# A change to a kernel

A Trainium2 kernel in raw Bass. Each change is traced through the code before it is run; then its result is given, and at the end why.

## The inputs

From the reference program:

~~~python
kernel_name = 'mk_adaln_d2_jaxref_r8_4f6504'
~~~

The reference program's inputs, by name, type and shape:

~~~text
L0_attn_x: float32 [1, 2048, 256]
L0_attn_wq: float32 [256, 256]
L0_attn_wk: float32 [256, 256]
L0_attn_wv: float32 [256, 256]
L0_attn_wo: float32 [256, 256]
L0_ffn_W: float32 [256, 256]
L0_ffn_bias: float32 [256]
L0_ffn_rw1: float32 [64, 256]
L0_ffn_rb1: float32 [64]
L0_ffn_rw2: float32 [32, 64]
L0_ffn_rb2: float32 [32]
L0_ffn_A: float32 [16, 16, 256]
L0_ffn_B: float32 [16, 256, 16]
L0_ffn_gates: float32 [16]
L0_c: float32 [1, 256]
L0_wmod: float32 [256, 1536]
L1_attn_slope_rate: float32 [16, 1, 1]
L1_attn_Wqkv: float32 [6144, 256]
L1_attn_Wg: float32 [2048, 256]
L1_attn_norm_w: float32 [2048]
L1_attn_Wo: float32 [256, 2048]
L1_ffn_W_up: float32 [1024, 256]
L1_ffn_W_gate: float32 [1024, 256]
L1_ffn_W_down: float32 [256, 1024]
L1_c: float32 [1, 256]
L1_wmod: float32 [256, 1536]
~~~

## The kernel

This version passes the check below. Parts that the changes do not touch are left out, as marked.

~~~python
from contextlib import ExitStack
import concourse.bass as bass
from concourse import mybir
F32 = mybir.dt.float32
F32R = mybir.dt.float32r
BF16 = mybir.dt.bfloat16
U32 = mybir.dt.uint32
ALU = mybir.AluOpType
ACT = mybir.ActivationFunctionType
AX = mybir.AxisListType
P = 128
S = 2048
D = 256
KD = D // P
TILES = S // P
GT = 4
GROUPS = TILES // GT
GN = GT * P
LN_EPS = 1e-5
H0, DK = 16, 16
HG = 4
# ... lines 22 to 26 left out
RHID, EXPERTS = 64, 16
# ... lines 28 to 33 left out
class Stage:
    def __init__(self, nc, ctx, stage, *names):
        self.nc = nc
        self.made = {n: ctx.enter_context(nc.semaphore(f"{stage}_{n}")) for n in names}
    def __getitem__(self, name):
        return self.made[name]
    def clear(self):
        for s in self.made.values():
            self.nc.gpsimd.sem_clear(s)
        self.nc.all_engine_barrier()
class Chain:
    def __init__(self, eng, sem):
        self.eng, self.sem, self.n = eng, sem, 0
    def did(self, ins):
        ins.then_inc(self.sem, 1)
        self.n += 1
    def settle(self):
        self.eng.wait_ge(self.sem, self.n)
    def link(self, ins):
        self.did(ins)
        self.settle()
# ... lines 55 to 58 left out
LN_SEMS = ("ln_stats", "ln_std", "ln_xn", "ln_tr", "ln_ha", "ln_hv", "ln_hi", "ln_lo", "vec")
class Norm:
    def __init__(self, nc, ctx, name, ident, eps, banks):
        sb = lambda n, s: ctx.enter_context(nc.sbuf_tensor(f"{name}_{n}", s, F32))
# ... lines 63 to 67 left out
        self.ident, self.eps, self.banks = ident, eps, banks
    def vector(self, nc, v, chain, sem, x4):
        self.moments(nc, v, chain, sem, x4)
        self.normalize(nc, v, chain, sem, x4)
    def moments(self, nc, v, chain, sem, x4):
        for t in range(GT):
            chain.did(nc.vector.bn_stats(self.stats[:, t, :], x4[:, t, :]))
        chain.settle()
        for t in range(GT):
            last = nc.vector.bn_aggr(self.mv[:, t, :], self.stats[:, t, :])
        last.then_inc(sem["ln_stats"], 1)
    def normalize(self, nc, v, chain, sem, x4):
        v.wait_ge(sem["ln_std"], 1)
        chain.link(nc.vector.reciprocal(self.rstd[:], self.std[:]))
        for t in range(GT):
            last = nc.vector.tensor_scalar(self.xn[:, t, :], x4[:, t, :], self.mv[:, t, 0:1],
                                           self.rstd[:, t:t + 1], ALU.subtract, ALU.mult)
        last.then_inc(sem["ln_xn"], 1)
    def scalar_std(self, nc, a, sem):
        a.wait_ge(sem["ln_stats"], 1)
        nc.scalar.activation(self.std[:], self.mv[:, :, 1], ACT.Sqrt, bias=self.eps[:]).then_inc(sem["ln_std"], 1)
    def tensor(self, nc, pe, sem):
        pe.wait_ge(sem["ln_xn"], 1)
        for k in range(KD):
            for t in range(GT):
                last = nc.tensor.transpose(self.banks[k][:, t * P:(t + 1) * P],
                                           self.xn[:, t, k * P:(k + 1) * P], self.ident[:])
        last.then_inc(sem["ln_tr"], 1)
    def split(self, nc, a, v, sem, h, hi, lo):
        if a is not None:
            a.wait_ge(sem["ln_ha"], 1)
            nc.scalar.copy(hi[:, 0, :], h[:, 0, :]).then_inc(sem["ln_hi"], 1)
            a.wait_ge(sem["ln_hv"], 1)
            nc.scalar.copy(hi[:, 1, :], h[:, 1, :]).then_inc(sem["ln_hi"], 1)
        if v is not None:
            v.wait_ge(sem["ln_hv"], 1)
            for k in range(KD):
                v.wait_ge(sem["ln_hi"], k + 1)
                nc.vector.tensor_tensor(lo[:, k, :], h[:, k, :], hi[:, k, :].bitcast(F32),
                                        ALU.subtract).then_inc(sem["ln_lo"], 1)
    def modulate(self, nc, a, v, sem, hT, scale1, shift):
        if a is not None:
            a.wait_ge(sem["ln_tr"], 1)
            nc.scalar.activation(hT[:, 0, :], self.banks[0][:], ACT.Identity, bias=shift[:, 0:1],
                                 scale=scale1[:, 0:1]).then_inc(sem["ln_ha"], 1)
        if v is not None:
# ... lines 114 to 120 stand in the diff
        scT = sb("scT", [P, 2, KD])
# ... lines 122 to 181 stand in the diff
        sb = lambda n, s, dt=F32: c.enter_context(nc.sbuf_tensor(f"rf_{n}", s, dt))
        norm = Norm(nc, c, "rf", ident, eps, bank[0:2])
        hT = sb("hT", [P, KD, GN])
        wqk = sb("wqk", [P, KD, 2 * D])
        wv = sb("wv", [P, KD, D])
        cos = sb("cos", [P, TILES, DK])
        sin = sb("sin", [P, TILES, DK])
        straight = sb("straight", [P, 2, 2 * D])
        crossed = sb("crossed", [P, 2, 2 * D])
# ... lines 191 to 203 stand in the diff
                sp.dma_start(wqk[:], ins["wqk"]).then_inc(sem["load"], 16)
                sp.dma_start(wv[:], ins["wv"]).then_inc(sem["load"], 16)
# ... lines 206 to 284 stand in the diff
    maxima = [(s, piece) for s, (_, cq) in enumerate(steps) for piece in pieces(cq)]
    exps = [(s, kb, h) for s, (_, cq) in enumerate(steps) for kb in range(GT * (cq + 1)) for h in range(HG)]
    pe = dve = act = 0.0
    reduced, exped = [], []
    parts, rows = {}, {}
    m = e = shifted = 0
    while e < len(exps):
        s, kb, h = exps[e]
        if shifted < len(steps) and shifted <= s + 1 and parts.get(shifted, 1e9) <= max(pe, act if shifted > s else 0):
            order.append(("shift", shifted))
            pe += 0.3
            act = max(act, pe) + 2.0
            rows[shifted] = act
            shifted += 1
            continue
        can_m = m < len(maxima) and maxima[m][0] <= s + 3
        can_e = s in rows and (rows[s] <= pe or not can_m)
        if not can_e and not can_m:
            pe = max(pe, parts[shifted])
            continue
        at_m = max(pe, reduced[m - 3] if m >= 3 else 0.0)
        at_e = max(pe, exped[e - 3] if e >= 3 else 0.0)
        if can_m and (not can_e or (at_m <= at_e + 0.3 and dve <= act)):
            step, piece = maxima[m]
            order.append(("max", step, piece))
            pe = at_m + piece[4] / 2400
            dve = max(dve, pe + 0.1) + piece[4] / 960 + 0.07
            reduced.append(dve)
            m += 1
            if m == len(maxima) or maxima[m][0] != step:
                dve += 0.15
                parts[step] = dve + 1.5
        else:
            w = GN - max(0, kb - GT * steps[s][1]) * P
            order.append(("exp", s, kb, h))
            pe = max(at_e, rows[s]) + w / 2400
# ... lines 321 to 323 left out
            if h == HG - 1:
                pe = max(pe, exped[e - HG - 1] if e > HG else 0.0) + 0.85 * w / GN
                if kb == 1 and s:
                    order.append(("turn", s - 1))
                    pe, dve, act = pe + 0.25, dve + 0.5, act + 0.5
    return steps, order + [("turn", len(steps) - 1)]
# ... lines 330 to 332 left out
def rope_attention(nc, bank, v_all, attn, ident, parts_dram, ins):
    steps, order = attention_order()
    with ExitStack() as c:
        sb = lambda n, s, dt=F32: c.enter_context(nc.sbuf_tensor(f"ra_{n}", s, dt))
# ... lines 337 to 349 left out
        sem = Stage(nc, c, "ra", "load", "next", "vg", "pm", "red", "neg", "mp", "trm", "shift", "sc", "exp",
                    "av", "avs", "trn", "norm", "vec", "pool")
        PM, ST, AV, TR = bank[0:3], bank[3:6], bank[6], bank[7]
# ... lines 353 to 358 left out
        def load_stacks(sp, gi, group, done):
            for side, dst, parts in ((0, qst, Q_PART), (1, kst, K_PART)):
                for j, which in enumerate(parts):
                    src = parts_dram[side, which, bass.ds(group * (HG * DK), HG * DK), :]
                    sp.dma_start(dst[j * DK:(j + 1) * DK, gi, :, :],
                                 src.rearrange("(h r) s -> r h s", r=DK)).then_inc(done, 16)
        with nc.Block() as block:
            @block.sync
            def _(sp):
                sp.dma_start(mask_f[:], ins["mask"]).then_inc(sem["load"], 16)
                load_stacks(sp, 0, 0, sem["next"])
                sp.wait_ge(sem["next"], LOADS)
            @block.vector
            def _(v):
                nc.vector.memset(kst[TERMS:P, 0], 1.0)
                nc.vector.memset(mp[:], 0.0)
                nc.vector.tensor_copy(identb[:], ident[:])
                v.wait_ge(sem["load"], 16)
                nc.vector.tensor_copy(mask[:], mask_f[:])
            @block.gpsimd
            def _(gp):
                chain = Chain(gp, sem["pool"])
                chain.link(nc.gpsimd.memset(kst[TERMS:P, 1], 1.0))
                chain.link(nc.gpsimd.memset(vg[:], 0.0))
                nc.gpsimd.memset(vg[:, :, :, :, DK:DK + 1], 1.0)
        sem.clear()
        with nc.Fori(0, HGROUPS // 2) as turn:
            with nc.Block() as block:
                @block.sync
                def _(sp):
                    load_stacks(sp, 1, turn * 2 + 1, sem["load"])
                    sp.wait_ge(sem["av"], first_block[last_of_first + 1])
                    load_stacks(sp, 0, 2 - turn * 2, sem["next"])
                    sp.wait_ge(sem["next"], LOADS)
                @block.gpsimd
                def _(gp):
                    chain = Chain(gp, sem["pool"])
                    for gi in range(2):
                        src = v_all[:, :, bass.ds((turn * 2 + gi) * (HG * DK), HG * DK)]
# ... lines 398 to 400 left out
                    for s in range(len(steps)):
                        gp.wait_ge(sem["neg"], s + 1)
# ... lines 403 to 406 left out
                        nc.gpsimd.tensor_tensor(to[:, :, 2], r, to[:, :, 1], ALU.subtract).then_inc(sem["mp"], 1)
                @block.vector
                def _(v):
                    chain = Chain(v, sem["vec"])
                    def normalize(s):
                        gi, cq = steps[s]
                        v.wait_ge(sem["trn"], s + 1)
                        tr = TR[:].rearrange("p (t h w) -> p t h w", t=GT, h=HG)
                        chain.link(nc.vector.reciprocal(rec[:], tr[:, :, :, DK]))
                        dst = attn[:, cq * GT:(cq + 1) * GT, bass.ds((turn * 2 + gi) * (HG * DK), HG * DK)]
                        nc.vector.tensor_tensor(dst.rearrange("p t (h d) -> p t h d", h=HG), tr[:, :, :, 0:DK],
                                                rec[:].unsqueeze(3).to_broadcast([P, GT, HG, DK]),
                                                ALU.mult).then_inc(sem["norm"], 1)
                    n, waiting = 0, None
                    for entry in order:
                        if entry[0] == "max":
# ... lines 423 to 431 left out
                            if waiting is not None and n >= waiting[1]:
                                normalize(waiting[0])
# ... lines 434 to 443 left out
                def _(a):
# ... lines 445 to 450 left out
                    for entry in order:
# ... lines 452 to 458 left out
                            last.then_inc(sem["shift"], 1)
                        if entry[0] == "exp":
# ... lines 461 to 467 left out
                            nc.scalar.activation(prob[:, b % 2, h, off:GN], ST[e % 3][:, off:GN], ACT.Exp,
                                                 scale=float(DK) ** -0.5).then_inc(sem["exp"], 1)
# ... lines 470 to 474 left out
                def _(pe):
# ... lines 476 to 490 left out
                    for entry in order:
                        s = entry[1]
                        gi, cq = steps[s]
                        if entry[0] == "max":
                            row, h, t, p, w = entry[2]
                            if n == first_piece[first_of_second]:
                                pe.wait_ge(sem["load"], LOADS)
# ... lines 498 to 507 left out
                        if entry[0] == "shift":
                            pe.wait_ge(sem["mp"], s + 1)
                            if turned:
                                pe.wait_ge(sem["norm"], turned)
                            for t in range(GT):
                                rows = mp[:, s, t * HG:(t + 1) * HG, :].rearrange("p h w -> p (h w)")
# ... lines 514 to 521 left out
                                pe.wait_ge(sem["shift"], s + 1)
# ... lines 523 to 540 left out
                            pe.wait_ge(sem["shift"], shifted)
                            if turned:
                                pe.wait_ge(sem["norm"], turned)
# ... lines 544 to 549 left out
def routed_ffn(nc, bank, x, attn, ident, eps, mods, gates, ins):
    with ExitStack() as c:
        sb = lambda n, s, dt=F32: c.enter_context(nc.sbuf_tensor(f"ff_{n}", s, dt))
        norm = Norm(nc, c, "ff", ident, eps, bank[0:2])
        hT = sb("hT", [P, KD, GN])
# ... lines 555 to 562 left out
        vrows = sb("rows", [1, 2, EXPERTS])
# ... lines 564 to 570 left out
        top = sb("top", [P, GT, 8])
# ... lines 572 to 579 left out
        sem = Stage(nc, c, "ff", *LN_SEMS, "wo", "load", "stage", "atr", "aT", "y", "h1", "sig", "r1", "logit",
                    "gap", "sm", "base", "wxa", "wtr", "wxaT", "xdone")
        loads = (("wbase", wbase), ("wexp", wexp), ("rw1", rw1), ("rw2", rw2), ("rb1", rb1),
                 ("rows", vrows), ("bias", bias), ("iota", iota))
        rows = lambda g: x[:, bass.ds(g * GT, GT), :]
# ... lines 585 to 615 left out
        factor, shift = mods[:, 0, 1, 1, :], mods[:, 0, 1, 0, :]
        with nc.Block() as block:
            @block.sync
            def _(sp):
                sp.dma_start(wo[:], ins["wo"]).then_inc(sem["wo"], 16)
                for name, dst in loads:
                    sp.dma_start(dst[:], ins[name]).then_inc(sem["load"], 16)
            @block.scalar
            def _(a):
                take_attention(a, 0)
                copy_attention(a)
                norm.scalar_std(nc, a, sem)
                norm.modulate(nc, a, None, sem, hT, factor, shift)
            @block.tensor
            def _(pe):
                turn_attention(pe)
                pe.wait_ge(sem["wo"], 16)
                project_out(pe)
                norm.tensor(nc, pe, sem)
            @block.vector
            def _(v):
                chain = Chain(v, sem["vec"])
                nc.vector.memset(ones[:], 1.0)
                add_attention(v, chain, 0)
                norm.normalize(nc, v, chain, sem, rows(0))
                norm.modulate(nc, None, v, sem, hT, factor, shift)
                v.wait_ge(sem["load"], 16 * len(loads))
                nc.vector.tensor_tensor(brow[:], vrows[:, 0, :], vrows[:, 1, :], ALU.add)
# ... lines 644 to 649 left out
        def turn(g, first=False, last=False):
            with nc.Block() as block:
# ... lines 652 to 669 left out
                def _(pe):
# ... lines 671 to 676 left out
                    for k in range(KD):
                        mm = nc.tensor.matmul(bank[2][0:RHID, :], rw1[:, k, :], hT[:, k, :],
# ... lines 679 to 686 left out
                    for t in range(GT):
                        to = bank[3][:, t * EXPERTS:(t + 1) * EXPERTS]
                        nc.tensor.matmul(to, r1[:, t * P:(t + 1) * P], rw2[:], start=True, stop=False)
                        mm = nc.tensor.matmul(to, ones[:], brow[:], start=False, stop=True)
# ... lines 691 to 696 left out
                    for k in range(KD):
                        for t in range(GT):
                            mm = nc.tensor.transpose(bank[2 + k][:, t * P:(t + 1) * P],
# ... lines 700 to 710 left out
                    chain = Chain(v, sem["vec"])
# ... lines 712 to 749 left out
        turn(0, first=True)
# ... lines 751 to 755 left out
            def _(v):
                finish(v, Chain(v, sem["vec"]), GROUPS - 1)
# ... lines 758 to 760 left out
        norm = Norm(nc, c, "df", ident, eps, bank[0:2])
        h = c.enter_context(nc.sbuf_tensor("df_h", [P, KD, GN], F32))
        sem = Stage(nc, c, "df", *LN_SEMS, "save")
# ... lines 764 to 767 left out
                def _(v):
                    norm.vector(nc, v, Chain(v, sem["vec"]), sem, x[:, bass.ds(g * GT, GT), :])
                    norm.modulate(nc, None, v, sem, h, mods[:, 1, 0, 1, :], mods[:, 1, 0, 0, :])
                    norm.split(nc, None, v, sem, h, hi, lo)
                @block.scalar
                def _(a):
                    norm.scalar_std(nc, a, sem)
                    norm.modulate(nc, a, None, sem, h, mods[:, 1, 0, 1, :], mods[:, 1, 0, 0, :])
                    norm.split(nc, a, None, sem, h, hi, lo)
                @block.tensor
                def _(pe):
                    norm.tensor(nc, pe, sem)
                @block.sync
                def _(sp):
                    sp.dma_start(x_dram[:, bass.ds(g * GT, GT), :], x[:, bass.ds(g * GT, GT), :])\
                      .then_inc(sem["save"], 16)
                    sp.wait_ge(sem["save"], 16)
            sem.clear()
def decay_attention(nc, bank, x, hT, mods, ident, gates, x_dram, ins):
    with ExitStack() as c:
        sb = lambda n, s, dt=F32: c.enter_context(nc.sbuf_tensor(f"da_{n}", s, dt))
# ... lines 789 to 816 left out
        sem = Stage(nc, c, "da", "load", "next", "small", "sneg", "dec", "vec", "proj", "evac", "ktr",
                    "ktok", "qd", "dl", "st", "sc", "sm", "o", "oT", "sq", "ssum", "g", "og", "ogh", "ogl", "y", "yadd",
                    "ss", "rstd", "wh", "wl", "woh", "wol")
        PROJ, KTR, SC, DL, OB, YB = bank[0:2], bank[2], bank[3], bank[4], bank[5], bank[6:8]
# ... lines 821 to 841 left out
            def _(sp):
                sp.dma_start(nw[:], ins["nw"]).then_inc(sem["load"], 16)
                sp.dma_start(slope[:], ins["slope"]).then_inc(sem["load"], 16)
                sp.dma_start(steps[:], ins["steps"]).then_inc(sem["load"], 16)
                load_pair(sp, 0, sem["next"])
                sp.wait_ge(sem["load"], 48)
            @block.vector
            def _(ve):
                nc.vector.memset(yacc[:], 0.0)
                nc.vector.memset(state[:, 0, :], 0.0)
                nc.vector.memset(ones[:], 1.0)
                nc.vector.memset(reps[:], RMS_EPS)
                for part in (*wo, *ogs):
                    nc.vector.memset(part[:].bitcast(F32), 0.0)
            @block.scalar
            def _(a):
                a.wait_ge(sem["next"], 16)
                for kind in columns:
                    split_weights(kind, a=a)
            @block.gpsimd
            def _(gp):
                nc.gpsimd.memset(ssum[:], 0.0)
                for kind in columns:
                    split_weights(kind, gp=gp)
# ... lines 866 to 887 left out
        with nc.Fori(0, PAIRS) as pr:
            with nc.Block() as block:
                @block.sync
                def _(sp):
                    load_pair(sp, (pr + 1) % PAIRS, sem["next"])
                    sp.dma_start(wo_raw[:], ins["wo1"][bass.ds(pr, 1)].rearrange("o p k n -> (o p) k n"))\
                      .then_inc(sem["load"], 16)
                    sp.wait_ge(sem["next"], 16)
# ... lines 896 to 954 left out
                    a.wait_ge(sem["load"], 16)
# ... lines 956 to 958 left out
                def _(pe):
                    def project(item):
# ... lines 961 to 971 left out
                        else:
                            at = (column[kind] + h) * D1
# ... lines 974 to 1047 left out
                def _(gp):
                    nc.gpsimd.tensor_copy(small[:, :, 0], slope[:, bass.ds(pr * 2, 2)])
                    nc.gpsimd.tensor_copy(small[:, :, 1], nw[:, bass.ds(pr * 2, 2)]).then_inc(sem["small"], 1)
                    def decay_queries(h):
                        gp.wait_ge(sem["dec"], 1)
                        for j in range(GROUPS):
# ... lines 1054 to 1056 left out
                            at = slice(j * GN, (j + 1) * GN)
# ... lines 1058 to 1061 left out
                    def outs(h):
                        for j in range(GROUPS):
                            n = h * GROUPS + j
                            at = slice(j * GN, (j + 1) * GN)
# ... lines 1066 to 1083 left out
                def _(ve):
                    chain = Chain(ve, sem["vec"])
# ... lines 1086 to 1117 left out
                    def weigh_gate(h, j):
                        n = h * GROUPS + j
                        ve.wait_ge(sem["evac"], nth[("g", h, j)] + 1)
                        at = gT[:, n % 2, :]
# ... lines 1122 to 1145 left out
        with nc.Block() as block:
            @block.tensor
            def _(pe):
                for t in range(TILES):
                    last = nc.tensor.matmul(bank[0][:, t:t + 1], ssum[:, t * P:(t + 1) * P], ones[:], start=True, stop=True)
                last.then_inc(sem["ss"], 1)
                for _ in share(pe):
                    pass
            @block.sync
            def _(sp):
                sp.dma_start(v[:], x_dram).then_inc(sem["load"], 16)
            @block.scalar
            def _(a):
                a.wait_ge(sem["ss"], 1)
                nc.scalar.activation(rms[:, 0, :], bank[0][:, 0:TILES], ACT.Sqrt, bias=reps[:],
                                     scale=1.0 / F1).then_inc(sem["rstd"], 1)
            @block.vector
            def _(ve):
                chain = Chain(ve, sem["vec"])
# ... lines 1165 to 1173 left out
                ve.wait_ge(sem["load"], 16)
                nc.vector.tensor_tensor(x[:], yacc[:], v[:], ALU.add)
        sem.clear()
def ternary_ffn(nc, bank, x, ident, eps, mods, gates, ins, out):
    with ExitStack() as c:
        sb = lambda n, s, dt=F32: c.enter_context(nc.sbuf_tensor(f"tf_{n}", s, dt))
        norm = Norm(nc, c, "tf", ident, eps, bank[0:2])
        h = sb("h", [P, KD, GN])
        hT = [sb("hh", [P, KD, S], F32R), sb("hl", [P, KD, S], F32R)]
# ... lines 1183 to 1187 left out
        scale = sb("scale", [P, 3])
        half = sb("half", [P, 2, 3])
# ... lines 1190 to 1193 left out
        sem = Stage(nc, c, "tf", *LN_SEMS, "load", "load2", "load3", "abs", "sum", "half", "low", "up", "gate", "silu",
                    "hid", "hidh", "hidl", "down", "store", "xdone")
# ... lines 1196 to 1199 left out
        rows = lambda g: x[:, bass.ds(g * GT, GT), :]
        parts = lambda g: [part[:, :, bass.ds(g * GN, GN)] for part in hT]
        factor, shift = mods[:, 1, 1, 1, :], mods[:, 1, 1, 0, :]
        with nc.Block() as block:
            @block.sync
            def _(sp):
                for i, name in enumerate(("wup", "wgate", "wdown")):
                    sp.dma_start(raw[:, i, :], ins[name]).then_inc(sem[loaded[i]], 16)
            @block.scalar
            def _(a):
                norm.scalar_std(nc, a, sem)
                norm.modulate(nc, a, None, sem, h, factor, shift)
                norm.split(nc, a, None, sem, h, *parts(0))
            @block.vector
            def _(v):
                chain = Chain(v, sem["vec"])
                nc.vector.memset(ones[:], 1.0)
                norm.vector(nc, v, chain, sem, rows(0))
                for i in range(3):
                    v.wait_ge(sem[loaded[i]], 16)
                    nc.vector.tensor_reduce(asum[:, i:i + 1], raw[:, i, :], AX.X, ALU.add,
                                            apply_absolute_value=True).then_inc(sem["abs"], 1)
                    if i == 0:
                        norm.modulate(nc, None, v, sem, h, factor, shift)
                norm.split(nc, None, v, sem, h, *parts(0))
                v.wait_ge(sem["sum"], 1)
                chain.link(nc.vector.tensor_scalar(scale[:], bank[2][:, 0:3], 1.0 / (D * DE), 1e-8, ALU.mult, ALU.add))
                nc.vector.tensor_scalar(half[:, 0, :], scale[:], 0.5, None, ALU.mult).then_inc(sem["half"], 1)
                nc.vector.tensor_scalar(half[:, 1, :], scale[:], -0.5, None, ALU.mult).then_inc(sem["half"], 1)
                v.wait_ge(sem["half"], 2)
# ... lines 1230 to 1237 left out
            def _(gp):
                gp.wait_ge(sem["half"], 2)
                gp.wait_ge(sem["load3"], 16)
                nc.gpsimd.tensor_scalar(low[:, 2, :], raw[:, 2, :], half[:, 1, 2:3], None, ALU.is_lt)\
                  .then_inc(sem["low"], 1)
            @block.tensor
            def _(pe):
                norm.tensor(nc, pe, sem)
                pe.wait_ge(sem["abs"], 3)
                nc.tensor.matmul(bank[2][:, 0:3], ones[:], asum[:], start=True, stop=True).then_inc(sem["sum"], 1)
        sem.clear()
        def finish(v, chain, g):
# ... lines 1250 to 1255 left out
            nc.vector.tensor_tensor(rows(g), rows(g), upd[:], ALU.add).then_inc(sem["xdone"], 1)
        def store(sp, g):
            sp.wait_ge(sem["xdone"], 1)
            sp.dma_start(out[:, bass.ds(g * GT, GT), :], rows(g)).then_inc(sem["store"], 16)
            sp.wait_ge(sem["store"], 16)
        def turn(g, first=False, last=False):
            with nc.Block() as block:
                @block.tensor
                def _(pe):
                    high, low_ = parts(g)
                    for e in range(KE):
                        for w, banks, done, used in ((wu, bank[2:4], "up", "silu"), (wg, bank[4:6], "gate", "hid")):
                            if e >= 2:
                                pe.wait_ge(sem[used], e - 1)
                            for k in range(KD):
                                nc.tensor.matmul(banks[e % 2][:], w[:, k, e * P:(e + 1) * P], high[:, k, :],
                                                 start=(k == 0), stop=False)
                                mm = nc.tensor.matmul(banks[e % 2][:], w[:, k, e * P:(e + 1) * P], low_[:, k, :],
                                                      start=False, stop=(k == KD - 1))
                            mm.then_inc(sem[done], 1)
# ... lines 1276 to 1279 left out
                    for t in range(GT):
                        at = bank[6 + t // 2][:, (t % 2) * D:(t % 2 + 1) * D]
                        for e in range(KE):
# ... lines 1283 to 1285 left out
                            for part in hids:
                                mm = nc.tensor.matmul(at, part[:, e, t * P:(t + 1) * P], wd[:, e, :],
                                                      start=(e == 0 and part is hids[0]),
                                                      stop=(e == KE - 1 and part is hids[1]))
                    mm.then_inc(sem["down"], 1)
                @block.scalar
                def _(a):
                    for e in range(KE + 1):
                        if e < KE:
# ... lines 1295 to 1297 left out
                            nc.scalar.activation(act[:, e % 2, :], bank[2 + e % 2][:], ACT.Silu,
                                                 scale=scale[:, 0:1]).then_inc(sem["silu"], 1)
                        if e:
                            a.wait_ge(sem["hid"], e)
                            nc.scalar.copy(hids[0][:, e - 1, :], hid[:, (e - 1) % 2, :]).then_inc(sem["hidh"], 1)
                        if e == 1 and not last:
                            norm.scalar_std(nc, a, sem)
                        if e == 5 and not last:
                            norm.modulate(nc, a, None, sem, h, factor, shift)
                        if e == 6 and not last:
                            norm.split(nc, a, None, sem, h, *parts(g + 1))
                @block.gpsimd
                def _(gp):
                    for e in range(KE):
                        gp.wait_ge(sem["hidh"], e + 1)
                        nc.gpsimd.tensor_tensor(hids[1][:, e, :], hid[:, e % 2, :], hids[0][:, e, :].bitcast(F32),
                                                ALU.subtract).then_inc(sem["hidl"], 1)
                @block.vector
                def _(v):
                    chain = Chain(v, sem["vec"])
                    for e in range(KE):
                        v.wait_ge(sem["silu"], e + 1)
# ... lines 1320 to 1322 left out
                        nc.vector.scalar_tensor_tensor(hid[:, e % 2, :], bank[4 + e % 2][:], scale[:, 1:2],
                                                       act[:, e % 2, :], ALU.mult, ALU.mult).then_inc(sem["hid"], 1)
                        if e == 0 and not last:
                            norm.moments(nc, v, chain, sem, rows(g + 1))
                        if e == 1 and not last:
                            norm.normalize(nc, v, chain, sem, rows(g + 1))
                        if e == 2 and not first:
                            finish(v, chain, g - 1)
                        if e == 5 and not last:
                            norm.modulate(nc, None, v, sem, h, factor, shift)
                    if not last:
                        norm.split(nc, None, v, sem, h, *parts(g + 1))
                if not first:
                    @block.sync
                    def _(sp):
                        store(sp, g - 1)
            sem.clear()
        turn(0, first=True)
        with nc.Fori(1, GROUPS - 1) as g:
            turn(g)
        turn(GROUPS - 1, last=True)
        with nc.Block() as block:
            @block.vector
            def _(v):
                finish(v, Chain(v, sem["vec"]), GROUPS - 1)
            @block.sync
            def _(sp):
                store(sp, GROUPS - 1)
        sem.clear()
class Banks:
    def __init__(self, whole):
        self.whole = whole
        self.each = [whole[:, i, :] for i in range(8)]
    def __getitem__(self, i):
        return self.each[i]
def build(nc, ins, out, upto=99):
    parts_dram = nc.dram_tensor("qk_parts", [2, 3, D, S], BF16, kind="Internal").ap()
    x_dram = nc.dram_tensor("x_saved", [P, TILES, D], F32, kind="Internal").ap()
    with ExitStack() as ctx:
        sb = lambda n, s, dt=F32: ctx.enter_context(nc.sbuf_tensor(n, s, dt))
        bank = Banks(ctx.enter_context(nc.psum_tensor("psum", [P, 8, 512], F32)))
        x = sb("x", [P, TILES, D])
        ident = sb("ident", [P, P])
# ... lines 1366 to 1382 stand in the diff
                rope_front(nc, bank, x, v_all, ident, eps, mods, parts_dram, ins)
                rope_attention(nc, bank, v_all, attn, ident, parts_dram, ins)
            routed_ffn(nc, bank, x, attn, ident, eps, mods, gates, ins)
        with nc.sbuf_tensor("h1h", [P, KD, S], F32R) as high, nc.sbuf_tensor("h1l", [P, KD, S], F32R) as low:
            decay_front(nc, bank, x, (high, low), ident, eps, mods, x_dram)
            decay_attention(nc, bank, x, (high, low), mods, ident, gates, x_dram, ins)
        ternary_ffn(nc, bank, x, ident, eps, mods, gates, ins, out)
def lay_out(i, np):
    kp = lambda a: np.ascontiguousarray(a.reshape(-1, P, a.shape[-1]).transpose(1, 0, 2))
    o = {}
    o["x"] = i["L0_attn_x"].reshape(TILES, P, D).transpose(1, 0, 2)
    o["ident"] = np.eye(P, dtype=np.float32)
    for l in range(2):
        o[f"c{l}"] = i[f"L{l}_c"].reshape(KD, P).T
        o[f"wmod{l}"] = kp(i[f"L{l}_wmod"])
    o["wqk"] = kp(np.concatenate([i["L0_attn_wq"].T, i["L0_attn_wk"].T], axis=1))
    o["wv"] = kp(i["L0_attn_wv"].T)
    pos = np.arange(S, dtype=np.float32)[:, None]
    inv = np.float32(10000.0) ** (-(np.arange(0, DK, 2, dtype=np.float32) / np.float32(DK)))
    ang = (pos * inv.astype(np.float32)).astype(np.float32)
    cos, sin = np.cos(ang), np.sin(ang)
    cos = np.stack([cos, cos], -1).reshape(TILES, P, DK)
    sin = np.stack([-sin, sin], -1).reshape(TILES, P, DK)
    o["cos"] = cos.transpose(1, 0, 2).astype(np.float32)
    o["sin"] = sin.transpose(1, 0, 2).astype(np.float32)
    r = np.arange(P)
# ... lines 1409 to 1417 left out
    o["rows"] = np.stack([i["L0_ffn_rb2"][:EXPERTS], i["L0_ffn_gates"]]).reshape(1, 2, EXPERTS)
# ... lines 1419 to 1429 left out
    last = np.zeros((P, P), np.float32)
# ... lines 1431 to 1437 left out
def kernel(**inputs):
# ... lines 1439 to 1443 left out
    ins = {k: nc.dram_tensor(f"in_{k}", a.shape, mybir.dt.from_np(a.dtype), kind="ExternalInput").ap()
# ... lines 1445 to 1449 left out
~~~

## The check

Each version is built for the chip and then run in the instruction-level simulator with its race detector on. The run must end, and the outputs must be finite and agree with the reference within bounds. A version can fail by a data race, a semaphore race, a deadlock, NaN or inf, wrong values, a read of memory that it has not written, or a refusal by the build. The simulator fills memory that was never written with NaN and refuses most reads of bytes that still belong to an earlier tile.

## Change 1, to the kernel above

~~~diff
--- before.py
+++ after.py
@@ -114,7 +114,7 @@
             v.wait_ge(sem["ln_tr"], 1)
             nc.vector.tensor_scalar(hT[:, 1, :], self.banks[1][:], scale1[:, 1:2], shift[:, 1:2],
                                     ALU.mult, ALU.add).then_inc(sem["ln_hv"], 1)
-def modulation(nc, ctx, bank, mods, gates, ins):
+def modulation(nc, bank, x, ident, eps, mods, gates, ins):
     with ExitStack() as c:
         sb = lambda n, s: c.enter_context(nc.sbuf_tensor(f"mod_{n}", s, F32))
         cT = sb("cT", [P, 2, KD])
@@ -122,60 +122,73 @@
         scb = sb("scb", [P, 2, KD, P])
         ones = sb("ones", [P, P])
         wm = sb("wm", [P, 2, KD, 6 * D])
+        own = sb("own", [P, 2, 2 * 2 * KD, P])
         mag = sb("mag", [P, 2, 2, D])
         sgn = sb("sgn", [P, 2, 2, D])
-        sem = Stage(nc, c, "mod", "load", "silu", "rep", "cols", "rows", "vec")
+        sem = Stage(nc, c, "mod", "c", "wm0", "wm1", "ident", "x", "silu", "rep", "row", "own", "signed", "abs", "vec")
+        gate_at = ((1, 0), (2, D))
+        own_at = ((0, 0, 4), (1, D, 2), (2, 0, 2))
         with nc.Block() as block:
             @block.sync
             def _(sp):
                 for l in range(2):
-                    sp.dma_start(cT[:, l, :], ins[f"c{l}"]).then_inc(sem["load"], 16)
-                    sp.dma_start(wm[:, l], ins[f"wmod{l}"]).then_inc(sem["load"], 16)
+                    sp.dma_start(cT[:, l, :], ins[f"c{l}"]).then_inc(sem["c"], 16)
+                for l in range(2):
+                    sp.dma_start(wm[:, l], ins[f"wmod{l}"]).then_inc(sem[f"wm{l}"], 16)
+                    if l == 0:
+                        sp.dma_start(ident[:], ins["ident"]).then_inc(sem["ident"], 16)
+                sp.dma_start(x[:], ins["x"]).then_inc(sem["x"], 16)
+                sp.wait_ge(sem["x"], 16)
             @block.scalar
             def _(a):
-                a.wait_ge(sem["load"], 64)
+                a.wait_ge(sem["c"], 32)
                 nc.scalar.activation(scT[:], cT[:], ACT.Silu).then_inc(sem["silu"], 1)
+                for l in range(2):
+                    a.wait_ge(sem["signed"], l + 1)
+                    for n, (b, at) in enumerate(gate_at):
+                        last = nc.scalar.activation(mag[:, l, n, :], bank[3 * l + b][:, at:at + D], ACT.Abs, scale=2.0)
+                last.then_inc(sem["abs"], 1)
             @block.tensor
             def _(pe):
-                pe.wait_ge(sem["silu"], 1)
-                for l in range(2):
-                    for j in range(12):
-                        for k in range(KD):
-                            last = nc.tensor.matmul(bank[0][:, l * 12 + j:l * 12 + j + 1],
-                                                    wm[:, l, k, j * P:(j + 1) * P], scT[:, l, k:k + 1],
-                                                    start=(k == 0), stop=(k == KD - 1))
-                last.then_inc(sem["cols"], 1)
                 pe.wait_ge(sem["rep"], 1)
                 for l in range(2):
-                    for n, at in enumerate((2 * D, 5 * D)):
+                    pe.wait_ge(sem[f"wm{l}"], 16)
+                    for b in range(3):
                         for k in range(KD):
-                            last = nc.tensor.matmul(bank[1 + l][:, n * D:(n + 1) * D], scb[:, l, k, :],
-                                                    wm[:, l, k, at:at + D], start=(k == 0), stop=(k == KD - 1))
-                last.then_inc(sem["rows"], 1)
+                            mm = nc.tensor.matmul(bank[3 * l + b][:], scb[:, l, k, :],
+                                                  wm[:, l, k, b * 2 * D:(b + 1) * 2 * D],
+                                                  start=(k == 0), stop=(k == KD - 1))
+                        mm.then_inc(sem["row"], 1)
             @block.vector
             def _(v):
                 chain = Chain(v, sem["vec"])
+                nc.vector.memset(eps[:], LN_EPS)
                 chain.link(nc.vector.memset(ones[:], 1.0))
                 v.wait_ge(sem["silu"], 1)
                 for l in range(2):
                     for k in range(KD):
                         last = nc.vector.tensor_scalar(scb[:, l, k, :], ones[:], scT[:, l, k:k + 1], None, ALU.mult)
                 last.then_inc(sem["rep"], 1)
-                v.wait_ge(sem["cols"], 1)
+                v.wait_ge(sem["ident"], 16)
                 for l in range(2):
-                    for part in range(2):
-                        at = l * 12 + part * 6
-                        nc.vector.tensor_copy(mods[:, l, part, 0, :], bank[0][:, at:at + 2])
-                        nc.vector.tensor_scalar(mods[:, l, part, 1, :], bank[0][:, at + 2:at + 4], 1.0, None, ALU.add)
-                v.wait_ge(sem["rows"], 1)
-                for l in range(2):
-                    g = bank[1 + l][:].rearrange("p (n d) -> p n d", n=2)
-                    chain.link(nc.vector.tensor_copy(mag[:, l], g))
-                    chain.link(nc.vector.scalar_tensor_tensor(mag[:, l], mag[:, l], -1.0, mag[:, l], ALU.mult, ALU.max))
-                    chain.did(nc.vector.tensor_scalar(mag[:, l], mag[:, l], 0.25, None, ALU.max))
-                    chain.did(nc.vector.tensor_scalar(sgn[:, l], g, 0.0, 2.0, ALU.is_ge, ALU.mult))
-                chain.settle()
-                nc.vector.scalar_tensor_tensor(gates[:], sgn[:], -1.0, mag[:], ALU.add, ALU.mult)
+                    done = 0
+                    for b, at, blocks in own_at:
+                        v.wait_ge(sem["row"], 3 * l + b + 1)
+                        src = bank[3 * l + b][:, at:at + blocks * P].rearrange("p (n q) -> p n q", q=P)
+                        chain.did(nc.vector.tensor_tensor(own[:, l, done:done + blocks, :], src,
+                                                          ident[:].unsqueeze(1).to_broadcast([P, blocks, P]), ALU.mult))
+                        done += blocks
+                    for n, (b, at) in enumerate(gate_at):
+                        last = nc.vector.tensor_scalar(sgn[:, l, n, :], bank[3 * l + b][:, at:at + D], 0.0, 0.5,
+                                                       ALU.is_ge, ALU.subtract)
+                    last.then_inc(sem["signed"], 1)
+                    chain.settle()
+                    chain.link(nc.vector.tensor_reduce(mods[:, l].rearrange("p a b k -> p (a b k)"), own[:, l], AX.X,
+                                                       ALU.add))
+                    nc.vector.tensor_scalar(mods[:, l, :, 1, :], mods[:, l, :, 1, :], 1.0, None, ALU.add)
+                v.wait_ge(sem["abs"], 1)
+                v.wait_ge(sem["signed"], 2)
+                nc.vector.scalar_tensor_tensor(gates[:], mag[:], 0.5, sgn[:], ALU.max, ALU.mult)
         sem.clear()
 def rope_front(nc, bank, x, v_all, ident, eps, mods, parts_dram, ins):
     with ExitStack() as c:
@@ -191,13 +204,15 @@
         turned = sb("turned", [P, GT, 2 * D])
         part = sb("part", [P, 4, 3, GN], BF16)
         rest = sb("rest", [P, 4, GN])
-        sem = Stage(nc, c, "rf", *LN_SEMS, "load", "qk", "v", "turned", "vcopy", "tr", "high", "rest", "parts",
-                    "pool", "store")
+        sem = Stage(nc, c, "rf", *LN_SEMS, "load", "qk", "v", "turned", "vcopy", "high", "rest", "middle",
+                    "parts", "store")
         heads = 2 * D // DK
         pairs = lambda ap: ap.rearrange("p (h i two) -> p h i two", i=DK // 2, two=2)
         def table(t, g, n):
             row = t[:, bass.ds(g * GT + n, 1), :].rearrange("p one (i two) -> p one i two", two=2)
             return row.to_broadcast([P, heads, DK // 2, 2])
+        rows = lambda g: x[:, bass.ds(g * GT, GT), :]
+        factor, shift = mods[:, 0, 0, 1, :], mods[:, 0, 0, 0, :]
         with nc.Block() as block:
             @block.sync
             def _(sp):
@@ -206,79 +221,134 @@
                 sp.dma_start(cos[:], ins["cos"]).then_inc(sem["load"], 16)
                 sp.dma_start(sin[:], ins["sin"]).then_inc(sem["load"], 16)
                 sp.wait_ge(sem["load"], 64)
+            @block.vector
+            def _(v):
+                norm.vector(nc, v, Chain(v, sem["vec"]), sem, rows(0))
+                norm.modulate(nc, None, v, sem, hT, factor, shift)
+            @block.scalar
+            def _(a):
+                norm.scalar_std(nc, a, sem)
+                norm.modulate(nc, a, None, sem, hT, factor, shift)
+            @block.tensor
+            def _(pe):
+                norm.tensor(nc, pe, sem)
         sem.clear()
-        with nc.Fori(0, GROUPS) as g:
+        def high_part(a, j):
+            nc.scalar.copy(part[:, j, 0, :], bank[4 + j][:]).then_inc(sem["high"], 1)
+        def middle_part(a, j):
+            a.wait_ge(sem["rest"], j + 1)
+            nc.scalar.copy(part[:, j, 1, :], rest[:, j, :]).then_inc(sem["middle"], 1)
+        def rests(v):
+            for j in range(4):
+                v.wait_ge(sem["high"], j + 1)
+                nc.vector.tensor_tensor(rest[:, j, :], bank[4 + j][:], part[:, j, 0, :],
+                                        ALU.subtract).then_inc(sem["rest"], 1)
+        def low_parts(gp):
+            for j in range(4):
+                gp.wait_ge(sem["middle"], j + 1)
+                nc.gpsimd.tensor_tensor(part[:, j, 2, :], rest[:, j, :], part[:, j, 1, :],
+                                        ALU.subtract).then_inc(sem["parts"], 1)
+        def store_parts(sp, g):
+            for j in range(4):
+                sp.wait_ge(sem["parts"], j + 1)
+                half = (j % 2) * P
+                dst = parts_dram[j // 2, :, half:half + P, bass.ds(g * GN, GN)].rearrange("c p s -> p c s")
+                sp.dma_start(dst, part[:, j]).then_inc(sem["store"], 16)
+            sp.wait_ge(sem["store"], 64)
+        def all_parts(a):
+            for j in range(5):
+                if j < 4:
+                    high_part(a, j)
+                if j:
+                    middle_part(a, j - 1)
+        def turn(g, first=False, last=False):
             with nc.Block() as block:
                 @block.vector
                 def _(v):
                     chain = Chain(v, sem["vec"])
-                    norm.vector(nc, v, chain, sem, x[:, bass.ds(g * GT, GT), :])
-                    norm.modulate(nc, None, v, sem, hT, mods[:, 0, 0, 1, :], mods[:, 0, 0, 0, :])
+                    if not first:
+                        rests(v)
                     for t in range(GT):
                         v.wait_ge(sem["qk"], t + 1)
-                        chain.did(nc.vector.tensor_tensor(pairs(straight[:, t % 2, :]), pairs(bank[2][:]),
+                        chain.did(nc.vector.tensor_tensor(pairs(straight[:, t % 2, :]), pairs(bank[2 + t % 2][:]),
                                                           table(cos, g, t), ALU.mult))
                         chain.link(nc.vector.tensor_tensor(pairs(crossed[:, t % 2, :]),
-                                                           pairs(bank[2][:])[:, :, :, ::-1],
+                                                           pairs(bank[2 + t % 2][:])[:, :, :, ::-1],
                                                            table(sin, g, t), ALU.mult))
                         nc.vector.tensor_tensor(turned[:, t, :], straight[:, t % 2, :], crossed[:, t % 2, :],
                                                 ALU.add).then_inc(sem["turned"], 1)
-                    for j in range(4):
-                        v.wait_ge(sem["high"], j + 1)
-                        nc.vector.tensor_tensor(rest[:, j, :], bank[4 + j][:], part[:, j, 0, :],
-                                                ALU.subtract).then_inc(sem["rest"], 1)
+                        if t == 1 and not last:
+                            norm.moments(nc, v, chain, sem, rows(g + 1))
+                        if t == 2 and not last:
+                            norm.normalize(nc, v, chain, sem, rows(g + 1))
+                    if not last:
+                        norm.modulate(nc, None, v, sem, hT, factor, shift)
                 @block.scalar
                 def _(a):
-                    norm.scalar_std(nc, a, sem)
-                    norm.modulate(nc, a, None, sem, hT, mods[:, 0, 0, 1, :], mods[:, 0, 0, 0, :])
-                    for t in range(GT):
-                        a.wait_ge(sem["v"], t + 1)
-                        nc.scalar.copy(v_all[:, bass.ds(g * GT + t, 1), :],
-                                       bank[3][:, 0:D].unsqueeze(1)).then_inc(sem["vcopy"], 1)
-                    for j in range(4):
-                        a.wait_ge(sem["tr"], j + 1)
-                        nc.scalar.copy(part[:, j, 0, :], bank[4 + j][:]).then_inc(sem["high"], 1)
+                    if not first:
+                        all_parts(a)
+                    for i in range(GT // 2):
+                        if i == 1 and not last:
+                            norm.scalar_std(nc, a, sem)
+                        a.wait_ge(sem["v"], i + 1)
+                        nc.scalar.copy(v_all[:, bass.ds(g * GT + 2 * i, 2), :],
+                                       bank[i][:].rearrange("p (t n) -> p t n", t=2)).then_inc(sem["vcopy"], 1)
+                    if not last:
+                        norm.modulate(nc, a, None, sem, hT, factor, shift)
                 @block.tensor
                 def _(pe):
-                    norm.tensor(nc, pe, sem)
-                    pe.wait_ge(sem["ln_ha"], 1)
-                    pe.wait_ge(sem["ln_hv"], 1)
-                    for t in range(GT):
-                        if t:
-                            pe.wait_ge(sem["turned"], t)
-                        for k in range(KD):
-                            last = nc.tensor.matmul(bank[2][:], hT[:, k, t * P:(t + 1) * P], wqk[:, k, :],
-                                                    start=(k == 0), stop=(k == KD - 1))
-                        last.then_inc(sem["qk"], 1)
-                        if t:
-                            pe.wait_ge(sem["vcopy"], t)
-                        for k in range(KD):
-                            last = nc.tensor.matmul(bank[3][:, 0:D], hT[:, k, t * P:(t + 1) * P], wv[:, k, :],
-                                                    start=(k == 0), stop=(k == KD - 1))
-                        last.then_inc(sem["v"], 1)
-                    pe.wait_ge(sem["turned"], GT)
-                    for j in range(4):
-                        for t in range(GT):
-                            last = nc.tensor.transpose(bank[4 + j][:, t * P:(t + 1) * P],
-                                                       turned[:, t, j * P:(j + 1) * P], ident[:])
-                        last.then_inc(sem["tr"], 1)
-                @block.gpsimd
-                def _(gp):
-                    chain = Chain(gp, sem["pool"])
-                    for j in range(4):
-                        gp.wait_ge(sem["rest"], j + 1)
-                        chain.link(nc.gpsimd.tensor_copy(part[:, j, 1, :], rest[:, j, :]))
-                        nc.gpsimd.tensor_tensor(part[:, j, 2, :], rest[:, j, :], part[:, j, 1, :],
-                                                ALU.subtract).then_inc(sem["parts"], 1)
-                @block.sync
-                def _(sp):
-                    for j in range(4):
-                        sp.wait_ge(sem["parts"], j + 1)
-                        half = (j % 2) * P
-                        dst = parts_dram[j // 2, :, half:half + P, bass.ds(g * GN, GN)].rearrange("c p s -> p c s")
-                        sp.dma_start(dst, part[:, j]).then_inc(sem["store"], 16)
-                    sp.wait_ge(sem["store"], 64)
+                    def turn_tile(t):
+                        pe.wait_ge(sem["turned"], t + 1)
+                        for j in range(4):
+                            nc.tensor.transpose(bank[4 + j][:, t * P:(t + 1) * P],
+                                                turned[:, t, j * P:(j + 1) * P], ident[:])
+                    for i in range(GT // 2):
+                        for t in (2 * i, 2 * i + 1):
+                            if i:
+                                turn_tile(t - 2)
+                            for k in range(KD):
+                                mm = nc.tensor.matmul(bank[2 + t % 2][:], hT[:, k, t * P:(t + 1) * P], wqk[:, k, :],
+                                                      start=(k == 0), stop=(k == KD - 1))
+                            mm.then_inc(sem["qk"], 1)
+                        for t in (2 * i, 2 * i + 1):
+                            for k in range(KD):
+                                mm = nc.tensor.matmul(bank[i][:, (t % 2) * D:(t % 2 + 1) * D],
+                                                      hT[:, k, t * P:(t + 1) * P], wv[:, k, :],
+                                                      start=(k == 0), stop=(k == KD - 1))
+                        mm.then_inc(sem["v"], 1)
+                        if i == 0 and not first:
+                            pe.wait_ge(sem["rest"], 4)
+                    turn_tile(2)
+                    if not last:
+                        pe.wait_ge(sem["vcopy"], GT // 2)
+                        norm.tensor(nc, pe, sem)
+                    turn_tile(3)
+                if not first:
+                    @block.gpsimd
+                    def _(gp):
+                        low_parts(gp)
+                    @block.sync
+                    def _(sp):
+                        store_parts(sp, g - 1)
             sem.clear()
+        turn(0, first=True)
+        with nc.Fori(1, GROUPS - 1) as g:
+            turn(g)
+        turn(GROUPS - 1, last=True)
+        with nc.Block() as block:
+            @block.vector
+            def _(v):
+                rests(v)
+            @block.scalar
+            def _(a):
+                all_parts(a)
+            @block.gpsimd
+            def _(gp):
+                low_parts(gp)
+            @block.sync
+            def _(sp):
+                store_parts(sp, GROUPS - 1)
+        sem.clear()
 def attention_order():
     order = []
     steps = [(0, 3), (1, 3), (0, 2), (1, 2), (0, 1), (0, 0), (1, 1), (1, 0)]
@@ -1366,17 +1436,7 @@
         eps = sb("eps", [P, 1])
         mods = sb("mods", [P, 2, 2, 2, KD])
         gates = sb("gates", [P, 2, 2, D])
-        sem = Stage(nc, ctx, "top", "load")
-        with nc.Block() as block:
-            @block.sync
-            def _(sp):
-                sp.dma_start(x[:], ins["x"]).then_inc(sem["load"], 16)
-                sp.dma_start(ident[:], ins["ident"]).then_inc(sem["load"], 16)
-                sp.wait_ge(sem["load"], 32)
-            @block.vector
-            def _(v):
-                nc.vector.memset(eps[:], LN_EPS)
-        modulation(nc, ctx, bank, mods, gates, ins)
+        modulation(nc, bank, x, ident, eps, mods, gates, ins)
         with ExitStack() as c0:
             attn = c0.enter_context(nc.sbuf_tensor("attn", [P, TILES, D], F32))
             with nc.sbuf_tensor("v_all", [P, TILES, D], F32) as v_all:
~~~

### Trace

1. The diff, in order.
   - `modulation`: new signature. It loads `x`, `ident`, `cT` and `wm` on semaphores c, wm0, wm1, ident and x, and memsets `eps`. Row matmuls go to banks 3l+b (0 to 5). New buffer `own` serves a diagonal extraction into `mods`. ScalarE writes `mag` by Abs, and the gate formula changes.
   - `rope_front` semaphores: "tr" and "pool" go, "middle" comes. `rows`, `factor` and `shift` are new.
   - First rope block: the norm of group 0 is added (banks 0 and 1, `hT`).
   - Main loop: `turn(g, first, last)` is software-pipelined. q/k use banks 2 and 3, v uses banks 0 and 1, transposes use banks 4 to 7, and the splits are delayed by one group. A tail block follows.
   - `build`: the "top" stage is removed and the call is altered.

2. Who writes the moved inputs? The old block loaded `x` and `ident` and set `eps`. Now `sp.wait_ge(sem["x"], 16)` holds the block for x, VectorE waits ident ≥ 16 before reading `ident`, and `eps` is memset before `ones`. `scT` needs c = 32, which is both DMAs in full. PE waits wm0 and then wm1, one DMA each. Every DMA count is awaited before `sem.clear()`.

3. Row indices. Bank 3l+b holds columns 512b to 512b+511, one full 2 KiB bank. Gate 1 is columns 512 to 767: bank 1 at 0. Gate 2 is 1280 to 1535: bank 2 at 256. Both match `gate_at`. `own_at` takes 0 to 511 (4 blocks), 768 to 1023 (2) and 1024 to 1279 (2), so done runs 0, 4, 6, 8. `mods[:, l]` flattened has 2·2·2 = 8 entries: shift, scale, shift, scale. The order matches. Multiplying by the identity and summing over q leaves row[n·128+p] on partition p, the former column value. Reduce input [P,8,128], output [P,8].

4. Gate formula. `sgn` = (g≥0) − 0.5 = ±0.5, `mag` = |2g|. max(|2g|, 0.5)·(±0.5) = ±max(|g|, 0.25). The old form was (2 or 0, minus 1)·max(|g|, 0.25). They are equal, g = 0 included.

5. Can ScalarE and VectorE meet in a PSUM bank? The Trainium skill says that two engines in one bank and quadrant collide even when both read. VectorE reads banks 0, 1, 2, then increments signed to 1 on its last `sgn`. ScalarE reads banks 1 and 2 only after that, while VectorE moves to banks 3 to 5. For l=1, ScalarE waits signed = 2 and VectorE reads no PSUM afterwards. PE writes each bank once and row counts 1 to 6 match 3l+b+1. No shared bank at one time.

6. Same-engine dependencies on VectorE. The skill warns that a DVE read-after-write needs a semaphore. `own` is written by three `did` calls and then `chain.settle()`. The reduce is linked before the in-place +1. `sgn` is covered by `v.wait_ge(sem["signed"], 2)`, `mag` by abs ≥ 1 on the last Abs. `ones` is linked before use. Each product takes one PSUM tensor and one SBUF tensor, which is legal. Abs is in every table set according to the skill.

7. First rope block: ln_stats → ln_std → ln_xn → ln_tr → ln_ha/ln_hv, each at 1. `hT` for group 0 is finished at the block end. The sync engine waits load = 64 for four DMAs.

8. `turn(0, first=True)`, PE. t=0 writes bank 2 (qk 1), t=1 bank 3 (qk 2), then v tiles 0 and 1 go into the halves of bank 0 (v 1). Does the second v group's start harm the first? It clears bits, not data, and the first group had ended. At i=1, `turn_tile(0)` waits turned 1 before bank 2 is rewritten. Turned 1 follows the linked `crossed`, so both reads of bank 2 are finished. Tile 3 likewise waits turned 2 for bank 3. v tiles 2 and 3 go to bank 1 (v 2).

9. Norm of g+1 inside the turn. PE waits turned 3, then vcopy 2, then ln_xn, and writes banks 0 and 1 after ScalarE has copied both. Could `hT` be overwritten early? Modulate on both engines waits ln_tr, whose transpose comes after all eight q/k and eight v matmuls, and the skill says MATMULs complete in program order. `turn_tile(3)` touches banks 4 to 7 only, while modulate reads banks 0 and 1.

10. Does the ring of waits close? VectorE: t=0, t=1, moments, t=2, normalize (needs ln_std), t=3, modulate (needs ln_tr). ScalarE: v 1 copy, std (needs ln_stats, after t=1), v 2 copy, modulate. PE reaches v 2 with only turned 2, and qk 3 with turned 1. ln_xn comes after t=2 and needs only ScalarE's std, which ScalarE issues before waiting for v 2. Past ln_xn, turned 4 needs only qk 4. No circular wait.

11. Middle turn, g=1. VectorE begins with `rests`: high 1 to 4. ScalarE issues high 0, high 1, middle 0 (rest 1), high 2 and so on, never holding back a high that rest needs. VectorE reads bank 4+j after ScalarE has finished it, while ScalarE is on bank 5+j. PE waits rest 4 before its first transpose into banks 4 to 7, and rest 4 covers high 4. `low_parts` waits middle, which covers `rest` and the middle term; the store waits parts 1 to 4, which covers all three terms. Store reaches 64 before the block ends, so g=2 may rewrite `part`. GpSimd reads SBUF only.

12. Ends. `Fori(1, 3)` runs 1 and 2, then `turn(3, last=True)` does no norm of group 4, and `rows(4)` is never formed. Turns 1, 2, 3 store groups 0, 1, 2, and the tail stores group 3 from banks 4 to 7. All four v groups are written, two tiles per copy, [P,2,256] on both sides.

13. Clears. ln_ha, ln_hv and, in the last turn, vcopy have no waiter in the block. Their increments are engine completions before the block end and the clear; `routed_ffn` has the same shape of unwaited ln_ha. No DMA count is left open. `own` adds 8 KiB beside `wm` at 24 KiB and `x` at 16 KiB, far from the limit.

14. Weighing. The riskiest new access is PE's overwrite of banks 4 to 7 while the previous group's splits still read them; `pe.wait_ge(sem["rest"], 4)` closes it. Next is the reuse of banks 0 and 1, closed by the vcopy wait. Values, indices and waits agree throughout. What remains is a rule of the builder or detector that the printed lines do not show. The forecast is a pass.

Verdict before the run: it passes the check (chance of passing: 87 in 100).

### Result

The version passed the check.

## Why change 1 passed

A near version failed with a semaphore race:

~~~text
SemaphoreRace: DVE (I-97) waits for semaphore $103 mod_x >= 16, which can be met by SP (I-55) (incremented it to 16) and also by SP (I-57) (incremented it to 32): on hardware the wait may pass after either.
~~~

From that version to this one:

~~~diff
--- before.py
+++ after.py
@@ -126,5 +126,5 @@
         mag = sb("mag", [P, 2, 2, D])
         sgn = sb("sgn", [P, 2, 2, D])
-        sem = Stage(nc, c, "mod", "c", "wm0", "wm1", "x", "silu", "rep", "row", "own", "signed", "abs", "vec")
+        sem = Stage(nc, c, "mod", "c", "wm0", "wm1", "ident", "x", "silu", "rep", "row", "own", "signed", "abs", "vec")
         gate_at = ((1, 0), (2, D))
         own_at = ((0, 0, 4), (1, D, 2), (2, 0, 2))
@@ -137,7 +137,7 @@
                     sp.dma_start(wm[:, l], ins[f"wmod{l}"]).then_inc(sem[f"wm{l}"], 16)
                     if l == 0:
-                        sp.dma_start(ident[:], ins["ident"]).then_inc(sem["x"], 16)
+                        sp.dma_start(ident[:], ins["ident"]).then_inc(sem["ident"], 16)
                 sp.dma_start(x[:], ins["x"]).then_inc(sem["x"], 16)
-                sp.wait_ge(sem["x"], 32)
+                sp.wait_ge(sem["x"], 16)
             @block.scalar
             def _(a):
@@ -170,5 +170,5 @@
                         last = nc.vector.tensor_scalar(scb[:, l, k, :], ones[:], scT[:, l, k:k + 1], None, ALU.mult)
                 last.then_inc(sem["rep"], 1)
-                v.wait_ge(sem["x"], 16)
+                v.wait_ge(sem["ident"], 16)
                 for l in range(2):
                     done = 0
~~~

The place most easily broken is VectorE's first read of `ident`, now loaded in the same block that uses it. `v.wait_ge(sem["ident"], 16)` keeps it right: `ident` has its own semaphore, one DMA raises it by 16, so only that DMA can meet the wait.

In the near version `ident` and `x` both incremented "x". SP (I-55) took it to 16 and SP (I-57) to 32, likely the `ident` load and the `x` load in that order. VectorE's `v.wait_ge(sem["x"], 16)` could be met after either, which is what the message reports. The Trainium skill explains it: DMAs on one issuing engine do not complete in FIFO order, and two in flight on one semaphore can fill each other's count. The product with `ident` could then read bytes not yet loaded.

The separation also makes SP's closing wait `sp.wait_ge(sem["x"], 16)` name the single `x` load. The two `cT` loads still share "c", but `a.wait_ge(sem["c"], 32)` asks for their full sum, which only both can give. The rule comes from the message and the skill's DMA page.

On a chip. No chip run of this version is shown, and a pass in the simulator leaves that open.

The trace in hindsight. The forecast was right. Step 2 decided it: it notes that VectorE waits for ident at 16, that c = 32 is both DMAs, and that wm0 and wm1 carry one DMA each.

In step 6, "Abs is in every table set according to the skill" is supported: the skill says cheap functions such as abs appear in every set. Its "`sgn` is covered by `v.wait_ge(sem["signed"], 2)`" holds for both l.

Recounted: `own` is 2·8·128·4 = 8 KiB, `wm` 2·2·1536·4 = 24 KiB, `x` 16·256·4 = 16 KiB.

The pass settles, for the checker, the unwaited ln_ha and ln_hv of step 13 and the overwrite of banks 4 to 7 in step 14. Step 13's comparison with `routed_ffn` leaned partly on left-out lines.

To carry over. When a DMA load moves into the block that uses it, check that the wait for the load, by the consumer or by an engine whose later increment the consumer waits for, either names a semaphore raised by that load alone or asks for the full sum of the loads that share it, leaving out only loads ordered after the wait or after the loads that it counts.
